# PSUM bank reassignment and rescheduling around the last two batches: transposes of batch 14, and Gram, attention outputs and means of batch 15

A Trainium2 kernel in raw Bass, reviewed for correctness before it was run.

## The reference

~~~python
import numpy as np
import jax
import jax.numpy as jnp
def _softmax(x, axis=-1):
    return jax.nn.softmax(x, axis=axis)
def _gelu(x):
    return jax.nn.gelu(x, approximate=True)
def _silu(x):
    return jax.nn.silu(x)
def _sigmoid(x):
    return jax.nn.sigmoid(x)
def _layernorm(x, axis=-1, eps=1e-05):
    m = jnp.mean(x, axis=axis, keepdims=True)
    v = jnp.var(x, axis=axis, keepdims=True)
    return (x - m) / jnp.sqrt(v + eps)
def _scatter_add(tgt, idx, src, axis=0):
    return tgt.at[idx].add(src)
def _segment_sum(src, seg, n):
    return jax.ops.segment_sum(src, seg, n)
kernel_name = 'mk_decoder_postln_d1_seqx_r2_14f615'
def setup_inputs(seed: int=0):
    np.random.seed(seed)
    _w = jnp.asarray
    def _rec_inputs():
        import jax
        import jax.numpy as jnp
        _rk = jax.random.key(seed)
        x = -0.000125 + 0.9999 * jax.random.normal(jax.random.fold_in(_rk, 1), (16, 512, 512), jnp.float32)
        _lenS = 512 - jax.random.randint(jax.random.fold_in(_rk, 7), (16,), 0, max(1, 512 // 4) + 1, jnp.int32)
        _lenS2 = 512 - jax.random.randint(jax.random.fold_in(_rk, 8), (16,), 0, max(1, 512 // 4) + 1, jnp.int32)
        _ctx_1024P = jax.random.normal(jax.random.fold_in(_rk, 11), (16, 16, 512), jnp.float32)
        _ctx_1024c = jax.random.dirichlet(jax.random.fold_in(_rk, 511), 0.3 * jnp.ones((16,), jnp.float32), (16, 512))
        _ctx_1024t = jnp.einsum('bsk,bkd->bsd', _ctx_1024c, _ctx_1024P)
        _ctx_1024t = _ctx_1024t * jax.lax.rsqrt(jnp.mean(jnp.square(_ctx_1024t)) + 1e-12) * 0.953939
        ctx_1024 = -1.52775e-05 + 0.999936 * (_ctx_1024t + 0.3 * jax.random.normal(jax.random.fold_in(_rk, 611), (16, 512, 512), jnp.float32))
        return (x, ctx_1024)
    x, ctx_1024 = _rec_inputs()
    def _L0_attn_setup():
        import jax, jax.numpy as jnp
        import numpy as np
        N_EMBD = 512
        N_HEAD = 16
        HEAD_SIZE = N_EMBD // N_HEAD
        B, T = (8, 2048)
        EPS = 0.001
        key = jax.random.key(seed)
        k1, k2, k3 = jax.random.split(key, 3)
        x = jax.random.normal(k1, (B, T, N_EMBD), dtype=jnp.float32)
        Wqkv = jax.random.normal(k2, (3 * N_EMBD, N_EMBD), dtype=jnp.float32) * 0.02
        bqkv = jnp.zeros((3 * N_EMBD,), dtype=jnp.float32)
        Wproj = jax.random.normal(k3, (N_EMBD, N_EMBD), dtype=jnp.float32) * 0.02
        bproj = jnp.zeros((N_EMBD,), dtype=jnp.float32)
        scale = jnp.asarray(1.0 / np.sqrt(HEAD_SIZE), dtype=jnp.float32)
        return {'x': x, 'Wqkv': Wqkv, 'bqkv': bqkv, 'Wproj': Wproj, 'bproj': bproj, 'scale': scale}
    _L0_attn_all = _L0_attn_setup()
    _L0_attn_in = {k: v for k, v in _L0_attn_all.items() if k in ('Wqkv', 'bqkv', 'Wproj', 'bproj', 'scale')}
    del _L0_attn_all
    def _L0_xattn_setup():
        import jax, jax.numpy as jnp
        import numpy as np
        N_HEADS = 4
        IN_FEATURES = 512
        def _channel_attention(qm, km, vm, scale):
            b, n, c = qm.shape
            d = c // N_HEADS
            qh = qm.reshape(b, n, N_HEADS, d).transpose(0, 2, 3, 1)
            kh = km.reshape(b, n, N_HEADS, d).transpose(0, 2, 3, 1)
            vh = vm.reshape(b, n, N_HEADS, d).transpose(0, 2, 3, 1)
            scores = jnp.einsum('bhdn,bhen->bhde', qh, kh) * scale
            attn = jax.nn.softmax(scores, axis=-1)
            out = jnp.einsum('bhde,bhen->bhdn', attn, vh)
            return out.transpose(0, 3, 1, 2).reshape(b, n, c)
        key = jax.random.key(seed)
        ks = jax.random.split(key, 20)
        B, HW, C = (2, 8192, 512)
        inp = {'q': jax.random.normal(ks[0], (B, HW, C), dtype=jnp.float32), 'k': jax.random.normal(ks[1], (B, HW, C), dtype=jnp.float32), 'v': jax.random.normal(ks[2], (B, HW, C), dtype=jnp.float32)}
        names = ['wqg', 'bqg', 'wkg', 'bkg', 'wvg', 'bvg', 'wql', 'bql', 'wkl', 'bkl', 'wvl', 'bvl', 'wp', 'bp']
        for i, n in enumerate(names):
            inp[n] = jax.random.normal(ks[3 + i], (C,), dtype=jnp.float32)
        return inp
    _L0_xattn_all = _L0_xattn_setup()
    _L0_xattn_in = {k: v for k, v in _L0_xattn_all.items() if k in ('wqg', 'bqg', 'wkg', 'bkg', 'wvg', 'bvg', 'wql', 'bql', 'wkl', 'bkl', 'wvl', 'bvl', 'wp', 'bp')}
    del _L0_xattn_all
    def _L0_ffn_setup():
        import jax, jax.numpy as jnp
        import numpy as np
        D_MODEL = 512
        D_FF = 2048
        NUM_EXPERTS = 8
        B, N = (16, 512)
        key = jax.random.key(seed)
        ks = jax.random.split(key, 7)
        s_in = 1.0 / np.sqrt(D_MODEL)
        s_ff = 1.0 / np.sqrt(D_FF)
        return {'x': jax.random.normal(ks[0], (B, N, D_MODEL), dtype=jnp.float32), 'Wr': jax.random.uniform(ks[1], (D_MODEL, NUM_EXPERTS), jnp.float32, -s_in, s_in), 'br': jax.random.uniform(ks[2], (NUM_EXPERTS,), jnp.float32, -s_in, s_in), 'W1': jax.random.uniform(ks[3], (NUM_EXPERTS, D_MODEL, D_FF), jnp.float32, -s_in, s_in), 'b1': jax.random.uniform(ks[4], (NUM_EXPERTS, D_FF), jnp.float32, -s_in, s_in), 'W2': jax.random.uniform(ks[5], (NUM_EXPERTS, D_FF, D_MODEL), jnp.float32, -s_ff, s_ff), 'b2': jax.random.uniform(ks[6], (NUM_EXPERTS, D_MODEL), jnp.float32, -s_ff, s_ff)}
    _L0_ffn_all = _L0_ffn_setup()
    _L0_ffn_in = {k: v for k, v in _L0_ffn_all.items() if k in ('Wr', 'br', 'W1', 'b1', 'W2', 'b2')}
    del _L0_ffn_all
    return {'x': x, 'ctx_1024': ctx_1024, 'L0_attn_Wqkv': _L0_attn_in['Wqkv'], 'L0_attn_bqkv': _L0_attn_in['bqkv'], 'L0_attn_Wproj': _L0_attn_in['Wproj'], 'L0_attn_bproj': _L0_attn_in['bproj'], 'L0_attn_scale': _L0_attn_in['scale'], 'L0_xattn_wqg': _L0_xattn_in['wqg'], 'L0_xattn_bqg': _L0_xattn_in['bqg'], 'L0_xattn_wkg': _L0_xattn_in['wkg'], 'L0_xattn_bkg': _L0_xattn_in['bkg'], 'L0_xattn_wvg': _L0_xattn_in['wvg'], 'L0_xattn_bvg': _L0_xattn_in['bvg'], 'L0_xattn_wql': _L0_xattn_in['wql'], 'L0_xattn_bql': _L0_xattn_in['bql'], 'L0_xattn_wkl': _L0_xattn_in['wkl'], 'L0_xattn_bkl': _L0_xattn_in['bkl'], 'L0_xattn_wvl': _L0_xattn_in['wvl'], 'L0_xattn_bvl': _L0_xattn_in['bvl'], 'L0_xattn_wp': _L0_xattn_in['wp'], 'L0_xattn_bp': _L0_xattn_in['bp'], 'L0_ffn_Wr': _L0_ffn_in['Wr'], 'L0_ffn_br': _L0_ffn_in['br'], 'L0_ffn_W1': _L0_ffn_in['W1'], 'L0_ffn_b1': _L0_ffn_in['b1'], 'L0_ffn_W2': _L0_ffn_in['W2'], 'L0_ffn_b2': _L0_ffn_in['b2']}
def reference(x, ctx_1024, L0_attn_Wqkv, L0_attn_bqkv, L0_attn_Wproj, L0_attn_bproj, L0_attn_scale, L0_xattn_wqg, L0_xattn_bqg, L0_xattn_wkg, L0_xattn_bkg, L0_xattn_wvg, L0_xattn_bvg, L0_xattn_wql, L0_xattn_bql, L0_xattn_wkl, L0_xattn_bkl, L0_xattn_wvl, L0_xattn_bvl, L0_xattn_wp, L0_xattn_bp, L0_ffn_Wr, L0_ffn_br, L0_ffn_W1, L0_ffn_b1, L0_ffn_W2, L0_ffn_b2):
    import jax
    import jax.numpy as jnp
    def _L0_attn_ref(x, Wqkv, bqkv, Wproj, bproj, scale):
        import jax, jax.numpy as jnp
        import numpy as np
        N_EMBD = 512
        N_HEAD = 16
        HEAD_SIZE = N_EMBD // N_HEAD
        B, T = (8, 2048)
        EPS = 0.001
        Bsz, Tlen, C = x.shape
        H, D = (N_HEAD, HEAD_SIZE)
        qkv = jnp.einsum('btc,ec->bte', x, Wqkv) + bqkv
        q, k, v = jnp.split(qkv, 3, axis=-1)
        q = q.reshape(Bsz, Tlen, H, D) * scale
        k = k.reshape(Bsz, Tlen, H, D) * scale
        v = v.reshape(Bsz, Tlen, H, D)
        q = jax.nn.elu(q) + 1.0
        k = jax.nn.elu(k) + 1.0
        kv = k * v
        k_cumsum = jnp.cumsum(k, axis=1)
        kv_cumsum = jnp.cumsum(kv, axis=1)
        denom = jnp.einsum('bthd,bthd->bth', q, k_cumsum)
        denom = jnp.clip(denom, EPS, None)[..., None]
        y = q * kv_cumsum / denom
        y = y.reshape(Bsz, Tlen, C)
        return jnp.einsum('btc,ec->bte', y, Wproj) + bproj
    def _L0_xattn_ref(q, k, v, wqg, bqg, wkg, bkg, wvg, bvg, wql, bql, wkl, bkl, wvl, bvl, wp, bp):
        import jax, jax.numpy as jnp
        import numpy as np
        N_HEADS = 4
        IN_FEATURES = 512
        def _channel_attention(qm, km, vm, scale):
            b, n, c = qm.shape
            d = c // N_HEADS
            qh = qm.reshape(b, n, N_HEADS, d).transpose(0, 2, 3, 1)
            kh = km.reshape(b, n, N_HEADS, d).transpose(0, 2, 3, 1)
            vh = vm.reshape(b, n, N_HEADS, d).transpose(0, 2, 3, 1)
            scores = jnp.einsum('bhdn,bhen->bhde', qh, kh) * scale
            attn = jax.nn.softmax(scores, axis=-1)
            out = jnp.einsum('bhde,bhen->bhdn', attn, vh)
            return out.transpose(0, 3, 1, 2).reshape(b, n, c)
        scale = IN_FEATURES ** (-0.5)
        att_global = _channel_attention(q * wqg + bqg, k * wkg + bkg, v * wvg + bvg, scale)
        att_local = _channel_attention(q * wql + bql, k * wkl + bkl, v * wvl + bvl, scale)
        att = att_global + att_local
        return 2.0 * att * wp + bp
    def _L0_ffn_ref(x, Wr, br, W1, b1, W2, b2):
        import jax, jax.numpy as jnp
        import numpy as np
        D_MODEL = 512
        D_FF = 2048
        NUM_EXPERTS = 8
        B, N = (16, 512)
        scores = jnp.einsum('bh,he->be', x.mean(axis=1), Wr) + br
        top1 = jnp.argmax(scores, axis=-1)
        w1 = W1[top1]
        c1 = b1[top1]
        w2 = W2[top1]
        c2 = b2[top1]
        h = jax.nn.relu(jnp.einsum('bnh,bhf->bnf', x, w1) + c1[:, None, :])
        out = jnp.einsum('bnf,bfh->bnh', h, w2) + c2[:, None, :]
        return out
    x = _layernorm(x + _L0_attn_ref(x, L0_attn_Wqkv, L0_attn_bqkv, L0_attn_Wproj, L0_attn_bproj, L0_attn_scale), axis=-1)
    x = _layernorm(x + _L0_xattn_ref(x, ctx_1024, ctx_1024, L0_xattn_wqg, L0_xattn_bqg, L0_xattn_wkg, L0_xattn_bkg, L0_xattn_wvg, L0_xattn_bvg, L0_xattn_wql, L0_xattn_bql, L0_xattn_wkl, L0_xattn_bkl, L0_xattn_wvl, L0_xattn_bvl, L0_xattn_wp, L0_xattn_bp), axis=-1)
    x = _layernorm(x + _L0_ffn_ref(x, L0_ffn_Wr, L0_ffn_br, L0_ffn_W1, L0_ffn_b1, L0_ffn_W2, L0_ffn_b2), axis=-1)
    return x
_drawn_inputs = setup_inputs
def setup_inputs(seed=0):
    import zlib
    import numpy as np
    out = dict(_drawn_inputs(seed))
    spreads = {'L0_attn_bqkv': (0.0, 0.8), 'L0_attn_bproj': (0.0, 0.1)}
    factors = {'L0_attn_Wqkv': 8.0, 'L0_attn_Wproj': 8.0, 'L0_ffn_b1': 5.453, 'L0_ffn_b2': 4.437}
    for name, (base, spread) in spreads.items():
        noise = np.random.default_rng([zlib.crc32(name.encode()), seed]).standard_normal(out[name].shape)
        drawn = base * np.exp(spread * noise) if base else spread * noise
        out[name] = jnp.asarray(drawn.astype(out[name].dtype))
    for name, factor in factors.items():
        out[name] = (out[name] * factor).astype(out[name].dtype)
    return out
~~~

## The kernel before

This version passed the check below.

Parts that the change does not touch are left out, as marked.

~~~python
import numpy as np
import concourse.bass as bass
from concourse import mybir
from contextlib import ExitStack
F32 = mybir.dt.float32
F32R = mybir.dt.float32r
U32 = mybir.dt.uint32
ALU = mybir.AluOpType
ACT = mybir.ActivationFunctionType
AX = mybir.AxisListType
P = 128
NB = 16
T = 512
C = 512
CC = C // P
TT = T // P
HD = 32
NH = C // HD
XH = 4
DFF = 2048
FC = DFF // P
NE = 8
SEG = P // TT
SUM = 32
EPS_DEN = 0.001
EPS_LN = 1e-05
XSCALE = float(C) ** -0.5
HALVES = 2 * FC
JOBS = 3 * CC
NQ = 3
NR = 2
NW = 4
NX = 3
EARLY = 6
AHEAD = 8
LAST = FC - 4
WITH_SUMS = range(2, NB)
SEVEN = range(4, NB)
RING = 4
Q = C // 2
A11, A12, A22, S1, S2, S3, S4 = range(7)
LEFT = (A11, A12, A22, S2, S1, S3, S4)
B11, B21, T4, T2, T1, T3, B22 = range(7)
PRODUCTS = ((0, 1), (2,), (3, 4), (5, 6))
RINGS = (14, 15, 16, 17)
PREP = {"load": (2, 17), "combine T1": (2, 20), "load B22": (2, 21), "combine T2": (2, 24), "hi T1": (2, 26), "lo T1": (2, 27), "store T1": (2, 29),
# ... lines 47 to 49 left out
LOGITS_BY_DMA = range(2, NB - 1)
BY_DMA = range(2, NB - 1)
# ... lines 52 to 70 left out
JOB = [plan(*p) for p in ((0, 0, -12, -13), (1, 1, -10, -11), (2, 3, -5, -11), (4, 5, -3, -9), (5, 7, -1, -8), (6, 8, 0, -6), (10, 11, 2, 6), (11, 12, 2, 7), (12, 13, 4, 8), (14, 15, 5, 9), (15, 16, 8, 12), (16, 17, 9, 13))]
SPLIT_1 = plan(-1, 16)
LOAD_X = plan(17)
LOAD_CTXT = plan(18)
LOAD_XT = plan(20, 20, -11)
LOAD_CTX = plan(25, 23, 23)
DEN = plan(19, 17, 18)
RALL = plan(20, 18)
SPREAD = plan(21, 20, 21, 22)
HIGH = plan(22, 20, 21, 23)
LOW = plan(23, 21, 23, 25)
PROJECT = plan(25, 23, 25, 26)
CTX_SUM = plan(26, 25, 26, 27)
SPLIT_X = plan(29, 28, -6, 30)
NORM_1 = plan(31, 29, 30, 32)
GRAM = plan(33)
SCORES = plan(34, 33)
CTX_ROW = plan(35, 33, 36)
KEEP_CSUM = plan(28)
LOAD_CSUM = plan(31)
X_SUM = plan(36, 34, 37)
EXPS = plan(39, 36, 40)
WEIGH = plan(40, 37, 43)
TURN = plan(43, 41, 46)
KEEP_CONST = plan(42)
LOAD_CONST = plan(45)
ADD_CONST = plan(47)
CONST = plan(44, 43, 47)
ATTEND = plan(45, 43, 48)
NORM_2 = plan(51, 51, 53)
MEAN = plan(54, 53, 57)
LOGITS = plan(56)
GATHER = plan(56)
ROUTE = plan(56, 54, 59)
CHOOSE = plan(57, 57, 58)
FFN = plan(64, 62)
def build(nc, d, out):
    wq_dram = nc.dram_tensor("wq_scratch", [JOBS, P, 2 * CC * P], F32, kind="Internal").ap()
    wp_dram = nc.dram_tensor("wp_scratch", [7, P, 2, 2, Q], F32, kind="Internal").ap()
    csum_dram = nc.dram_tensor("csum_scratch", [NB, C], F32, kind="Internal").ap()
    const_dram = nc.dram_tensor("const_scratch", [NB, C], F32, kind="Internal").ap()
    with ExitStack() as ctx:
        def sb(name, shape, dt=F32):
            return ctx.enter_context(nc.sbuf_tensor(name, shape, dt))
        def sem(name):
            return ctx.enter_context(nc.semaphore(name))
# ... lines 117 to 130 left out
        X = [sb(f"x{n}", [P, TT, C]) for n in range(NX)]
# ... lines 132 to 137 left out
        WKG, BKG, WKL, BKL, WVG, BVG, WVL, BVL = range(8)
# ... lines 139 to 148 left out
        WQG, BQG, WQL, BQL, WP, BP = range(6)
# ... lines 150 to 170 left out
        M0, M1, M2, H_PS = (ctx.enter_context(nc.psum_tensor(n, [P, 512], F32)) for n in ("m0", "m1", "m2", "h_ps"))
        acc = [ctx.enter_context(nc.psum_tensor(f"acc{t}", [P, C], F32)) for t in range(TT)]
        AB = [M0, M1]
# ... lines 174 to 225 left out
        JOB_MM = (k_mm, v_mm, q_mm)
# ... lines 227 to 248 left out
        def raw_sum(b):
            return halves({S1: k_sum, S2: kv_sum, S3: e_f, S4: q}[b][:, :])
        def product_bank(o):
            return (M0, M1, M2)[o % 3]
        def by_column(row):
            return row.rearrange("(h p) -> p h", h=XH)
        def bank(a, j):
            return (acc if a == 1 or a == 2 and j < EARLY else AB)[j % 2]
        def out_bank(c, t):
            return (acc[2], acc[3], H_PS, M2)[t] if c == 0 else M2
        def tr_bank(b, j):
            return (M2, acc[2], acc[3], M0)[j] if b == 0 else (M2, M0, M1, M2)[j]
        def row_bank(c):
            return H_PS[:, :].rearrange("p (h e) -> p h e", h=XH) if c == 0 else by_head
        def ahead(a, j, t):
            return a == 1 and CC * j + t < AHEAD
        def tiles(x):
            return x.rearrange("p (t e) -> p t e", e=P)
        def tiles_of_two(x):
            return x.rearrange("p k (t e) -> p k t e", e=P)
        def numer(a):
            return X[NX - 1][:, :, :].rearrange("p c (t e) -> p c t e", e=P) if a == 1 else y
        def quarter_y(a, k, n):
            return numer(a)[:, 2 * k:2 * k + 2, 2 * n:2 * n + 2, :]
        def sums_copied(c):
            return c + 1 if c < WITH_SUMS.start else 2 * (c + 1) - WITH_SUMS.start
        def gram_out(c, h):
            if c not in WITH_SUMS:
                return by_head[:, h, :]
            return M2[:, h * (P + 1):h * (P + 1) + P + 1] if h < XH - 1 else H_PS[:, 0:P + 1]
        def qk(a):
            return raw[:, :, :].rearrange("p r (s n) -> p (r s) n", s=2) if a == 1 else xT_raw
        def y_hi(a):
            return x2T_hi if a == 1 else xT_hi
        def y_lo(a):
            return x2T_lo if a == 1 else xT_lo
        def context(c):
            return X[NX - 1][:, :, :].rearrange("p t (h e) -> p t h e", h=XH) if c == 1 else ctx_tok
        def staged(j):
# ... lines 288 to 301 left out
        MADE = 11
# ... lines 303 to 459 left out
        def _(pool):
# ... lines 461 to 507 left out
            def mix(i, h):
# ... lines 509 to 531 left out
                for t in range(TT):
                    if (c := at(i, h, ADD_CONST + t)) is not None and c in BY_DMA:
                        pool.wait_ge(const_in, 16 * (c - BY_DMA.start + 1))
                        pool.wait_ge(res2_done, TT * c + t + 1)
                        pool.tensor_tensor(X[c % NX][:, t, :], X[c % NX][:, t, :], const_b[:, :], ALU.add).then_inc(x1c_done, 1)
                if (c := at(i, h, CONST + 1)) is not None and c > 0 and c not in BY_DMA:
                    pool.wait_ge(kb_done, rank(c))
# ... lines 539 to 541 left out
                    for t in range(TT):
                        pool.tensor_tensor(X[c % NX][:, t, :], X[c % NX][:, t, :], const_b[:, :], ALU.add).then_inc(x1c_done, 1)
                if (a := at(i, h, LOAD_X + 1)) is not None:
                    pool.wait_ge(xtok_in, 16 * a + 16)
                    pool.dma_start(X[a % NX][:, :, :], d["b_proj"].broadcast_to([P, TT, C]), accum_op=ALU.add).then_inc(xb_done, 16)
                if (c := at(i, h, NORM_2)) is not None:
                    rstd_of(1, c)
                    pool.wait_ge(x2_done, TT * c + TT)
                    if c in WITH_SUMS:
                        pool.wait_ge(part_done, c)
                    else:
                        pool.wait_ge(sx_mm, c + 1)
                    if c > 0:
                        tile_sum(c, x2sum_done)
                if (a := at(i, h, CTX_SUM + 1)) is not None and a not in BY_DMA:
                    pool.wait_ge(csum_done, XH * a + XH)
                    if a == 1:
                        pool.wait_ge(out_mm, TT)
                    if a > 1:
                        pool.wait_ge(kb_mm, rank(a) - 1)
                    if a > 0:
                        pool.wait_ge(diag2_done, rank(a))
# ... lines 564 to 566 left out
                if (a := at(i, h, PROJECT + 2)) is not None and a in SEVEN:
                    pool.wait_ge(add_done, 7 * before(a) + 5)
                    pool.tensor_tensor(quarter(X[a % NX], 0, 1), quarter(X[a % NX], 0, 1), halves(mix_b), ALU.add).then_inc(late_done, 1)
                if (a := at(i, h, PROJECT + 3)) is not None and a in SEVEN:
                    pool.wait_ge(add_done, 7 * before(a) + 7)
                    for n in range(2):
                        pool.tensor_tensor(quarter(X[a % NX], 1, n), quarter(X[a % NX], 1, n), halves(mix_a), ALU.add).then_inc(late_done, 1)
                if (a := at(i, h, NORM_1)) is not None:
                    rstd_of(0, a)
# ... lines 576 to 579 left out
        def _(act):
            def split_job(j):
                act.wait_ge(w_in[j], 16)
                act.activation(held(j)[:, 0:C], staged(j), ACT.Copy).then_inc(wqhi_done, 1)
            def feature(a, cc, n):
                mm, done, col = ((k_mm, ek_done, CC + cc), (q_mm, eq_done, cc))[n]
# ... lines 586 to 623 left out
            def prepare(i, h):
                for n, (what, summed) in enumerate((("hi T1", mix_b), ("hi T2", mix_a), ("hi T4", mix_b), ("hi T3", mix_a))):
                    if now(i, h, what):
                        act.wait_ge(t_done, n + 1)
                        if n > 0:
                            act.wait_ge(wp_st, 16 * (6 + 2 * n))
                        act.activation(diag_hi, summed, ACT.Copy).then_inc(wphi_done, 1)
            def exps(c, v):
                act.wait_ge(nmax_done, 2 * c + v + 1)
# ... lines 633 to 637 left out
            def split_x2(b, j):
# ... lines 639 to 641 left out
                if (due := upto(b - 1, FC, FC)) is not None:
                    act.wait_ge(up_mm, due)
                act.activation(x2T_hi[:, j, :], tr_bank(b, j)[:, :], ACT.Copy).then_inc(x2hi_done, 1)
            def split_w(g):
                act.wait_ge(we_in[g % NR], 16 * (g // NR) + 16)
                if g >= NW:
                    act.wait_ge(down_mm, g - NW + 1)
                elif g == 0:
                    act.wait_ge(q_mm, 2 * CC)
                    for n in range(NQ):
                        act.wait_ge(wq_st[n], 16 * CC)
                act.activation(we_hi[:, g % NW, :], raw[:, g % NR, :], ACT.Copy).then_inc(whi_done, 1)
            def hidden(b, f):
                n = FC * b + f
# ... lines 656 to 658 left out
                if n >= 2:
                    act.wait_ge(hlo_done, n - 1)
                act.activation(hid[:, f % 2, :], up_bank(b, f)[:, :], ACT.Relu, bias=b1[:, b % 2, f:f + 1]).then_inc(h_done, 1)
                act.wait_ge(h_done, n + 1)
                if b == NB - 1 and f >= LAST:
                    act.wait_ge(proj_mm, NB * TT)
                elif n >= 2:
                    act.wait_ge(down_mm, n - 1)
                act.activation(h_part(h_hi, xT_hi, b, f), hid[:, f % 2, :], ACT.Copy).then_inc(hhi_done, 1)
            def mix(i, h):
                if (b := at(i, h, FFN)) is not None:
                    split_x2(b, 3)
                if (c := at(i, h, SCORES)) is not None and c in WITH_SUMS:
                    act.wait_ge(sc_done, 12 * c + 2)
                    act.wait_ge(sq_done, 3 * c - 1)
                    act.activation(s_x[:, 0:XH - 1], M2[:, 0:(XH - 1) * (P + 1)].rearrange("p (h e) -> p h e", h=XH - 1)[:, :, P], ACT.Copy).then_inc(sx_done, 1)
                    act.activation(s_x[:, XH - 1:XH], H_PS[:, P:P + 1], ACT.Copy).then_inc(sx_done, 1)
                for j, slot in enumerate(JOB):
                    if (a := at(i, h, slot)) is not None:
                        if a == 0 and 1 <= j <= JOBS - NQ:
                            split_job(j + NQ - 1)
                        if j % 3 != 1:
                            feature(a, j // 3, j % 3 // 2)
                if (c := at(i, h, KEEP_CSUM)) is not None and c in BY_DMA:
                    act.wait_ge(csum_done, XH * c + XH)
                    act.dma_start(by_column(csum_dram[c]), c_col[:, :], allow_slow_non_contiguous=True).then_inc(csum_st, 16)
                if (c := at(i, h, LOAD_CSUM)) is not None and c in BY_DMA:
                    act.wait_ge(csum_st, 16 * (c - BY_DMA.start + 1))
                    act.wait_ge(sc_done, 12 * (c - 1) + 4)
                    if c - 1 in LOGITS_BY_DMA:
                        act.wait_ge(part_done, c)
# ... lines 690 to 699 left out
                if (c := at(i, h, CTX_ROW)) is not None and c not in BY_DMA:
                    act.wait_ge(c_mm, rank(c) + 1)
                    if (due := upto(c - 1, 12, 4)) is not None:
                        act.wait_ge(sc_done, due)
                    act.activation(c_sb[:, :, :], row_bank(c), ACT.Copy).then_inc(cb_done, 1)
                if (c := at(i, h, X_SUM)) is not None and c not in WITH_SUMS:
                    act.wait_ge(sx_mm, c + 1)
                    if (due := upto(c - 1, 3, 2)) is not None:
                        act.wait_ge(sq_done, due)
                    act.activation(s_x[:, :], col_ps[:, :, 0], ACT.Copy).then_inc(sx_done, 1)
                for v in range(2):
                    if (c := at(i, h, EXPS + v)) is not None:
# ... lines 712 to 751 left out
                if (a := at(i, h, PROJECT)) is not None and a in SEVEN:
# ... lines 753 to 757 left out
                    else:
                        act.wait_ge(wplo_done, 5)
                    act.activation(mix_a, product_bank(0)[:, :], ACT.Copy).then_inc(p1_done, 1)
                prepare(i, h)
                if (a := at(i, h, CTX_SUM)) is not None:
# ... lines 763 to 772 left out
                        act.activation(const_b[:, :], ctx_T[:, hd, :], ACT.Copy,
                                       accum_out=c_col[:, hd:hd + 1]).then_inc(csum_done, 1)
                if at(i, h, SPLIT_1) == 0:
                    act.wait_ge(xT1_in, 32)
                    act.activation(x2T_hi[:, 0:2, :], hid[:, :, :], ACT.Copy).then_inc(xhi_done, 1)
                    act.activation(x2T_hi[:, 2:4, :], x1_rest, ACT.Copy).then_inc(xhi_done, 1)
                if (a := at(i, h, SPLIT_X)) is not None and a > 0 and inside(a + 1):
                    split_x(a + 1)
                if (c := at(i, h, FFN - 1)) is not None:
                    for j in range(3):
                        split_x2(c, j)
                if (a := at(i, h, NORM_1)) is not None:
                    normalise(0, a)
                if (e := at(i, h, GATHER)) is not None and e in LOGITS_BY_DMA:
                    act.wait_ge(part_done, e + 1)
                    if e > LOGITS_BY_DMA.start:
                        act.wait_ge(lsum_done, e - LOGITS_BY_DMA.start)
                    act.dma_start(logit_row, part_logits[:, 0:1], allow_slow_non_contiguous=True).then_inc(parts_in, 16)
            for t in range(CC):
                act.wait_ge(xT0_in[t], 16)
                act.activation(xT_hi[:, t, :], xT_raw[:, t, :], ACT.Copy).then_inc(xhi_done, 1)
                if t == 0:
                    split_job(0)
# ... lines 796 to 808 left out
        def _(dve):
# ... lines 810 to 955 left out
            def moments(n, b, tiles=range(TT)):
# ... lines 957 to 964 left out
                dve.tensor_scalar(var_e[:, n, some], mv[:, n, some, 1], EPS_LN, None, ALU.add).then_inc(ve_done[n], 1)
                dve.tensor_scalar(neg_m[:, n, some], mv[:, n, some, 0], -1.0, None, ALU.mult).then_inc(nm_done[n], 1)
            def normalise_rest(n):
                dve.wait_ge(shift_done[n], 1)
                for t in range(2, TT):
                    dve.tensor_scalar(X[0][:, t, :], X[0][:, t, :], rstd[:, n, t:t + 1], shift[:, n, t:t + 1],
                                      ALU.mult, ALU.add).then_inc((x1_done, x2_done)[n], 1)
            def residual1(a, t):
                dve.wait_ge(proj_mm, TT * a + t + 1)
# ... lines 974 to 976 left out
            def residual2(c, t):
# ... lines 978 to 980 left out
                x = X[c % NX][:, t, :]
                dve.tensor_tensor(x, out_bank(c, t)[:, :], x, ALU.add).then_inc(res2_done, 1)
            def residual3(z, t):
                if t < TT - 1:
# ... lines 985 to 994 left out
            def scores_inner(c):
                dve.wait_ge(g_mm, c + 1)
                if (due := upto(c - 1, 4 * XH, 4 * XH)) is not None:
                    dve.wait_ge(av_done, due)
                for v, wqv in enumerate((WQG, WQL)):
                    if c in WITH_SUMS:
                        some = XH - 1
                        dve.tensor_tensor(s_a[:, v, 0:some, :], M2[:, 0:some * (P + 1)].rearrange("p (h e) -> p h e", h=some)[:, :, 0:P],
                                          cols[:, wqv, 0:some].unsqueeze(2).broadcast_to([P, some, P]), ALU.mult)
                        dve.tensor_scalar(s_a[:, v, some, :], H_PS[:, 0:P], cols[:, wqv, some:XH], None, ALU.mult).then_inc(sc_done, 1)
                        continue
                    dve.tensor_tensor(s_a[:, v, :, :], by_head, per_channel(cols[:, wqv, :]), ALU.mult).then_inc(sc_done, 1)
            def scores_ctx(c):
                if c not in BY_DMA:
                    dve.wait_ge(cb_done, rank(c) + 1)
                else:
                    dve.wait_ge(csum_in, 16 * (c - BY_DMA.start + 1))
                for v, bq in enumerate((BQG, BQL)):
                    dve.tensor_tensor(a_v[:, v, :, :], c_sb[:, :, :], per_channel(cols[:, bq, :]), ALU.mult).then_inc(sc_done, 1)
                dve.wait_ge(sc_done, 12 * c + 4)
                for v in range(2):
                    dve.tensor_tensor(s_a[:, v, :, :], s_a[:, v, :, :], a_v[:, v, :, :], ALU.add).then_inc(sc_done, 1)
                for v, wk in enumerate((WKG, WKL)):
                    dve.wait_ge(sc_done, 12 * c + 5 + v)
                    dve.tensor_tensor(s_a[:, v, :, :], s_a[:, v, :, :], row(wk), ALU.mult).then_inc(sc_done, 1)
            def token_sums(c):
                dve.wait_ge(sx_done, sums_copied(c))
                dve.tensor_tensor(s_q[:, 0, :], s_x[:, :], cols[:, WQG, :], ALU.mult).then_inc(sq_done, 1)
                dve.tensor_tensor(s_q[:, 1, :], s_x[:, :], cols[:, WQL, :], ALU.mult).then_inc(sq_done, 1)
                dve.wait_ge(sq_done, 3 * c + 2)
                dve.tensor_tensor(s_q[:, :, :], s_q[:, :, :], nbq[:, :, :], ALU.add).then_inc(sq_done, 1)
            def scores_bias(c):
                dve.wait_ge(sq_done, 3 * c + 3)
                dve.wait_ge(sc_done, 12 * c + 6)
                for v, bk in enumerate((BKG, BKL)):
                    dve.tensor_tensor(a_v[:, v, :, :], row(bk), per_channel(s_q[:, v, :]), ALU.mult).then_inc(sc_done, 1)
            def scores_max(c):
                for v in range(2):
                    dve.wait_ge(sc_done, 12 * c + 9 + v)
                    dve.tensor_tensor(s_a[:, v, :, :], s_a[:, v, :, :], a_v[:, v, :, :], ALU.add).then_inc(sc_done, 1)
                for v in range(2):
                    dve.wait_ge(sc_done, 12 * c + 11 + v)
                    dve.reduce_max(neg_max[:, v, :], s_a[:, v, :, :], AX.X).then_inc(max_done, 1)
                for v in range(2):
                    dve.wait_ge(max_done, 2 * c + v + 1)
                    dve.tensor_scalar(neg_scaled[:, v, :], neg_max[:, v, :], -XSCALE, None, ALU.mult).then_inc(nmax_done, 1)
            def weigh(c, v):
                dve.wait_ge(exp_done, 2 * XH * c + (v + 1) * XH)
# ... lines 1043 to 1120 left out
            def split_x2(b, j):
                dve.wait_ge(x2hi_done, CC * b + j + 1)
                if (due := upto(b - 1, FC, FC)) is not None:
                    dve.wait_ge(up_mm, due)
                dve.tensor_tensor(x2T_lo[:, j, :], tr_bank(b, j)[:, :], x2T_hi[:, j, :].bitcast(F32), ALU.subtract).then_inc(x2lo_done, 1)
            def split_w(g):
                dve.wait_ge(whi_done, g + 1)
# ... lines 1128 to 1130 left out
            def hidden(b, f):
                n = FC * b + f
                dve.wait_ge(hhi_done, n + 1)
                if b == NB - 1 and f >= LAST:
                    dve.wait_ge(proj_mm, NB * TT)
                elif n >= 2:
                    dve.wait_ge(down_mm, n - 1)
                dve.tensor_tensor(h_part(h_lo, xT_lo, b, f), hid[:, f % 2, :], h_part(h_hi, xT_hi, b, f).bitcast(F32), ALU.subtract).then_inc(hlo_done, 1)
            def mix(i, h):
                if (b := at(i, h, FFN)) is not None:
                    split_x2(b, 3)
                if at(i, h, SCORES) == 0:
                    dve.wait_ge(consts_in, 16 * 4)
                    dve.wait_ge(masks_done, 3)
                    dve.reduce_sum(expert_sum[:, :], ident[:, :].rearrange("p (s r) -> p r s", s=CC)[:, 0:NE, :],
                                   AX.X).then_inc(experts_done, 1)
                for j, slot in enumerate(JOB):
                    if (a := at(i, h, slot)) is not None:
                        if a == 0 and 1 <= j <= JOBS - NQ:
# ... lines 1150 to 1247 left out
                    dve.wait_ge(xhi_done, CC + 1)
                    dve.tensor_tensor(x2T_lo[:, 0:2, :], hid[:, :, :], x2T_hi[:, 0:2, :].bitcast(F32), ALU.subtract).then_inc(xlo_done, 1)
                if at(i, h, NORM_1) == 0:
                    normalise_rest(0)
                if at(i, h, NORM_2) == 0:
                    normalise_rest(1)
                if (a := at(i, h, SPLIT_X + 1)) is not None and a > 0 and inside(a + 1):
                    split_x(a + 1)
                if (c := at(i, h, FFN - 1)) is not None:
                    for j in range(3):
                        split_x2(c, j)
            for t in range(CC):
                dve.wait_ge(xhi_done, t + 1)
                dve.tensor_tensor(xT_lo[:, t, :], xT_raw[:, t, :], xT_hi[:, t, :].bitcast(F32), ALU.subtract).then_inc(xlo_done, 1)
                if t == 0:
                    split_job(0)
            split_job(1)
            split_job(2)
            dve.wait_ge(small_in, 16 * 3)
            dve.tensor_scalar(sb_qkv[:, :], b_qkv[:, :], scale[:, 0:1], None, ALU.mult).then_inc(preset, 1)
            dve.tensor_scalar(nbq[:, 0, :], cols[:, BQG, :], float(T), None, ALU.mult).then_inc(preset, 1)
            dve.tensor_scalar(nbq[:, 1, :], cols[:, BQL, :], float(T), None, ALU.mult).then_inc(preset, 1)
            dve.tensor_scalar(wp2[:, :], cols[:, WP, :], 2.0, None, ALU.mult).then_inc(preset, 1)
            dve.wait_ge(made, MADE)
            dve.reduce_sum(low_rows[:, :], low_set[:, :], AX.X).then_inc(preset, 1)
# ... lines 1273 to 1293 left out
        def _(pe):
# ... lines 1295 to 1366 left out
            def product(a, o):
# ... lines 1368 to 1373 left out
                if o == 2:
                    pe.wait_ge(res2_done, TT * a)
                if o == 3:
                    pe.wait_ge(p1_done, k + 1)
# ... lines 1378 to 1391 left out
            def gram(c):
                pe.wait_ge(x1_done, TT * c + TT)
                pe.wait_ge(ctx_in, 16 * c + 16)
                if (due := upto(c - 1, TT, TT)) is not None:
                    pe.wait_ge(res2_done, due)
                if (due := upto(c - 1, CC, CC)) is not None:
                    pe.wait_ge(x2lo_done, due)
                if c in WITH_SUMS:
                    pe.wait_ge(made, MADE + 1)
                    pe.wait_ge(h_done, FC * (c - 1) + 1)
                wide = P + 1 if c in WITH_SUMS else P
                for h in range(XH):
                    hs = slice(h * P, h * P + P)
                    for t in range(TT):
                        last = pe.matmul(gram_out(c, h), X[c % NX][:, t, hs], context(c)[:, t, h, 0:wide], start=(t == 0), stop=(t == TT - 1))
                last.then_inc(g_mm, 1)
            def ctx_sums(c):
                pe.wait_ge(diag_done, rank(c) + 1)
                if c > 0:
                    pe.wait_ge(sc_done, 12 * c + 2)
                pe.matmul(row_bank(c), ones_r[:, :], diag[:, 0, :, :], start=True, stop=False)
                pe.matmul(row_bank(c), ones_r[:, :], diag[:, 1, :, :], start=False, stop=True).then_inc(c_mm, 1)
            def x_sums(c):
# ... lines 1415 to 1418 left out
                if c == 0 or c in BY_DMA:
                    pe.wait_ge(sc_done, 12 * c + 2)
                if c not in BY_DMA:
                    pe.wait_ge(cb_done, rank(c) + 1)
                for h in range(XH):
                    for t in range(TT if c == 0 else 1):
                        for k in range(0, P, SEG):
                            ks = slice(h * P + k, h * P + k + SEG)
                            last = pe.matmul(col_ps[k:k + SEG, h, :], X[0][:, t, ks] if c == 0 else x_sum[:, ks], ones[:, 0:SUM],
                                             start=(t == 0), stop=(c > 0 or t == TT - 1))
                last.then_inc(sx_mm, 1)
            def means(e):
                pe.wait_ge(res2_done, TT * e + TT)
                if e > 0:
                    pe.wait_ge(x2sum_done, (TT - 1) * e)
                for t in range(TT if e == 0 else 1):
                    if e == 0:
                        pe.wait_ge(x2_done, t + 1)
                    for j in range(CC):
                        js = slice(j * P, j * P + P)
                        last = pe.matmul(mean_ps[j * SEG:j * SEG + SEG, :], ones[:, 0:SEG], X[0][:, t, js] if e == 0 else x_sum[:, js],
                                         start=(t == 0), stop=(t == TT - 1 or e > 0))
                last.then_inc(mean_mm, 1)
            def route(e):
                if e == 0:
                    pe.wait_ge(experts_done, 1)
                pe.wait_ge(part_done, e + 1)
                pe.matmul(route_ps, part_logits[:, :], expert_sum[:, :], start=True, stop=True).then_inc(route_mm, 1)
            def attention_T(c):
                pe.wait_ge(asum_done, c + 1)
                pe.wait_ge(sx_done, sums_copied(c))
                for h in range(XH):
                    last = pe.transpose(M2[:, h * P:h * P + P], a_v[:, 0, h, :], ident[:, :])
# ... lines 1452 to 1457 left out
                pe.wait_ge(diag2_done, rank(c) + 1)
                pe.wait_ge(aT_done, c + 1)
                constant_rows(c, 0).then_inc(kb_mm, 1)
            def attend(c, t):
                if t == 0:
                    pe.wait_ge(aT_done, c + 1)
                    pe.wait_ge(ctxT_in, 16 * c + 16)
                    if c > 0 and c not in BY_DMA:
                        pe.wait_ge(kb_done, rank(c))
                elif c > 0:
                    pe.wait_ge(res2_done, TT * c + t)
                ps = out_bank(c, t)
                for h in range(XH):
                    last = pe.matmul(ps[:, h * P:h * P + P], ctx_T[:, h, t * P:t * P + P], aT[:, h, :], start=(c > 0 or h == 0),
                                     stop=(c > 0))
                if c == 0:
                    if t == 0:
                        pe.wait_ge(diag2_done, 1)
                    last = constant_rows(c, t)
                last.then_inc(out_mm, 1)
            def transpose_x2(b, j):
                if j == 0:
                    pe.wait_ge(x2_done, TT * b + TT)
                    if b not in LOGITS_BY_DMA:
                        pe.wait_ge(logit_done, b + 1)
                if b == 0 and j == 3:
                    pe.wait_ge(res1_done, 2 * TT)
                if j == 0 and b + 1 in SEVEN:
                    pe.wait_ge(add_done, 7 * before(b + 1) + 7)
                if b > 0 and j in (1, 2):
                    if (due := upto(b + 1, TT, TT + 1 - j)) is not None:
                        pe.wait_ge(res1_done, due)
                if b > 0 and j == 3:
                    pe.wait_ge(x2lo_done, CC * b + 1)
                for t in range(TT):
                    last = pe.transpose(tr_bank(b, j)[:, t * P:t * P + P], X[b % NX][:, t, j * P:j * P + P], ident[:, :])
                last.then_inc(tr_mm, 1)
            def up(b, f):
                g = FC * b + f
                pe.wait_ge(whi_done, g + 1)
                pe.wait_ge(wlo_done, g + 1)
                if b == NB - 1 and f > LAST:
                    pe.wait_ge(x2lo_done, CC * NB)
                elif g > 1:
                    pe.wait_ge(h_done, g - (g == 2))
                if g == 1:
                    pe.wait_ge(x2lo_done, 3)
                if f == 1 and b + 1 in WITH_SUMS:
                    pe.wait_ge(sx_done, sums_copied(b + 1))
                ps = up_bank(b, f)[:, :]
                for j in range(CC):
                    js = slice(j * P, j * P + P)
                    if f == 0:
                        pe.wait_ge(x2lo_done, CC * b + j + 1)
                    pe.matmul(ps, we_hi[:, g % NW, js], x2T_hi[:, j, :], start=(j == 0), stop=False)
                    pe.matmul(ps, we_hi[:, g % NW, js], x2T_lo[:, j, :], start=False, stop=False)
                    last = pe.matmul(ps, we_lo[:, g % NW, js], x2T_hi[:, j, :], start=False, stop=(j == CC - 1))
                last.then_inc(up_mm, 1)
            def down(b, f):
                g = FC * b + f
                pe.wait_ge(hhi_done, g + 1)
                pe.wait_ge(hlo_done, g + 1)
                for t in range(TT):
                    ts = slice(t * P, t * P + P)
                    if f == 0:
# ... lines 1523 to 1528 left out
                        if b == 0 and t > 1:
                            pe.wait_ge(x2lo_done, t)
                        if b == 0 and t == 3:
                            pe.wait_ge(h_done, 2)
                    for n, (hx, wx) in enumerate(((h_hi, we_hi), (h_hi, we_lo), (h_lo, we_hi))):
                        last = pe.matmul(acc[t][:, :], hx[:, f % 2, ts], wx[:, g % NW, C:], start=(f == 0 and n == 0),
# ... lines 1535 to 1544 left out
                    if t == 0:
                        pe.wait_ge(hhi_done, g + 1)
                        pe.wait_ge(hlo_done, g + 1)
                    for n, (hx, wx) in enumerate(((xT_hi, we_hi), (xT_hi, we_lo), (xT_lo, we_hi))):
                        last = pe.matmul(acc[t][:, :], hx[:, f - LAST, ts], wx[:, g % NW, C:], start=False,
                                         stop=(f == FC - 1 and n == 2))
                    if f == FC - 1:
                        last.then_inc(acc_mm if t < TT - 1 else down_mm, 1)
            def mix(i, h):
                if (b := at(i, h, FFN)) is not None:
                    transpose_x2(b, 3)
                for j, slot in enumerate(JOB):
                    if (a := at(i, h, slot)) is not None:
                        qkv(a, j // 3, j % 3)
                if (c := at(i, h, GRAM)) is not None:
                    gram(c)
                if (c := at(i, h, CTX_ROW)) is not None and c not in BY_DMA:
                    ctx_sums(c)
                if (c := at(i, h, X_SUM)) is not None and c not in WITH_SUMS:
# ... lines 1564 to 1583 left out
                for n in range(2):
                    if (a := at(i, h, SPREAD + n)) is not None:
                        spread_reciprocal(a, 2 * n)
                        spread_reciprocal(a, 2 * n + 1)
                if (c := at(i, h, MEAN)) is not None and c not in LOGITS_BY_DMA:
                    means(c)
                if (c := at(i, h, ROUTE)) is not None and c not in LOGITS_BY_DMA:
                    route(c)
                if (c := at(i, h, FFN - 1)) is not None:
                    for j in range(3):
                        transpose_x2(c, j)
                for t in range(TT):
                    if (a := at(i, h, PROJECT + t)) is not None and a not in SEVEN:
                        project(a, t)
                for t, some in enumerate(PRODUCTS):
                    if (a := at(i, h, PROJECT - 1 + t)) is not None and a in SEVEN:
                        for o in some:
                            product(a, o)
            pe.wait_ge(made, 2)
# ... lines 1603 to 1619 left out
def kernel(**inputs):
# ... lines 1621 to 1637 left out
    laid = {
# ... lines 1639 to 1652 left out
        "wr_by_block": np.tile(g["L0_ffn_Wr"].reshape(C // 32, 32, NE).transpose(1, 2, 0), (P // 32, 1, 1)),
# ... lines 1654 to 1659 left out
    for name, a in laid.items():
        a = np.ascontiguousarray(a)
        arrays[f"in_{name}"] = a
        d[name] = nc.dram_tensor(f"in_{name}", a.shape, mybir.dt.from_np(a.dtype), kind="ExternalInput").ap()
    out = nc.dram_tensor("out_dram", (NB, P, TT, C), F32, kind="ExternalOutput").ap()
# ... lines 1665 to 1669 left out
~~~

## The change

Near the end of the run no later batch needs banks M0 and M1 for its projections, so the last batches can spread over more PSUM. Batch 14 puts its four transposes in four different banks, with H_PS as the fourth, and issues and splits all four in the slot `FFN - 1`. Batch 15 puts the fourth head of its Gram matrix in M0, so it no longer waits on the feed-forward's use of H_PS. It also rotates its attention outputs over M2, M0 and M1, and takes its means directly from the normalised tiles instead of from a GpSimd tile sum.

~~~diff
--- before.py
+++ after.py
@@ -33,8 +33,9 @@
 NX = 3
 EARLY = 6
 AHEAD = 8
 LAST = FC - 4
+UNFILLED = NB - 2
 WITH_SUMS = range(2, NB)
 SEVEN = range(4, NB)
 RING = 4
 Q = C // 2
@@ -254,10 +255,14 @@
             return row.rearrange("(h p) -> p h", h=XH)
         def bank(a, j):
             return (acc if a == 1 or a == 2 and j < EARLY else AB)[j % 2]
         def out_bank(c, t):
+            if c == NB - 1:
+                return (M2, M0, M1, M2)[t]
             return (acc[2], acc[3], H_PS, M2)[t] if c == 0 else M2
         def tr_bank(b, j):
+            if b == UNFILLED:
+                return (M2, M0, M1, H_PS)[j]
             return (M2, acc[2], acc[3], M0)[j] if b == 0 else (M2, M0, M1, M2)[j]
         def row_bank(c):
             return H_PS[:, :].rearrange("p (h e) -> p h e", h=XH) if c == 0 else by_head
         def ahead(a, j, t):
@@ -274,9 +279,11 @@
             return c + 1 if c < WITH_SUMS.start else 2 * (c + 1) - WITH_SUMS.start
         def gram_out(c, h):
             if c not in WITH_SUMS:
                 return by_head[:, h, :]
-            return M2[:, h * (P + 1):h * (P + 1) + P + 1] if h < XH - 1 else H_PS[:, 0:P + 1]
+            return M2[:, h * (P + 1):h * (P + 1) + P + 1] if h < XH - 1 else fourth(c)[:, 0:P + 1]
+        def fourth(c):
+            return M0 if c == NB - 1 else H_PS
         def qk(a):
             return raw[:, :, :].rearrange("p r (s n) -> p (r s) n", s=2) if a == 1 else xT_raw
         def y_hi(a):
             return x2T_hi if a == 1 else xT_hi
@@ -550,9 +557,9 @@
                     if c in WITH_SUMS:
                         pool.wait_ge(part_done, c)
                     else:
                         pool.wait_ge(sx_mm, c + 1)
-                    if c > 0:
+                    if 0 < c < NB - 1:
                         tile_sum(c, x2sum_done)
                 if (a := at(i, h, CTX_SUM + 1)) is not None and a not in BY_DMA:
                     pool.wait_ge(csum_done, XH * a + XH)
                     if a == 1:
@@ -665,15 +672,15 @@
                 elif n >= 2:
                     act.wait_ge(down_mm, n - 1)
                 act.activation(h_part(h_hi, xT_hi, b, f), hid[:, f % 2, :], ACT.Copy).then_inc(hhi_done, 1)
             def mix(i, h):
-                if (b := at(i, h, FFN)) is not None:
+                if (b := at(i, h, FFN)) is not None and b != UNFILLED:
                     split_x2(b, 3)
                 if (c := at(i, h, SCORES)) is not None and c in WITH_SUMS:
                     act.wait_ge(sc_done, 12 * c + 2)
                     act.wait_ge(sq_done, 3 * c - 1)
                     act.activation(s_x[:, 0:XH - 1], M2[:, 0:(XH - 1) * (P + 1)].rearrange("p (h e) -> p h e", h=XH - 1)[:, :, P], ACT.Copy).then_inc(sx_done, 1)
-                    act.activation(s_x[:, XH - 1:XH], H_PS[:, P:P + 1], ACT.Copy).then_inc(sx_done, 1)
+                    act.activation(s_x[:, XH - 1:XH], fourth(c)[:, P:P + 1], ACT.Copy).then_inc(sx_done, 1)
                 for j, slot in enumerate(JOB):
                     if (a := at(i, h, slot)) is not None:
                         if a == 0 and 1 <= j <= JOBS - NQ:
                             split_job(j + NQ - 1)
@@ -778,9 +785,9 @@
                     act.activation(x2T_hi[:, 2:4, :], x1_rest, ACT.Copy).then_inc(xhi_done, 1)
                 if (a := at(i, h, SPLIT_X)) is not None and a > 0 and inside(a + 1):
                     split_x(a + 1)
                 if (c := at(i, h, FFN - 1)) is not None:
-                    for j in range(3):
+                    for j in range(CC if c == UNFILLED else 3):
                         split_x2(c, j)
                 if (a := at(i, h, NORM_1)) is not None:
                     normalise(0, a)
                 if (e := at(i, h, GATHER)) is not None and e in LOGITS_BY_DMA:
@@ -1000,9 +1007,9 @@
                     if c in WITH_SUMS:
                         some = XH - 1
                         dve.tensor_tensor(s_a[:, v, 0:some, :], M2[:, 0:some * (P + 1)].rearrange("p (h e) -> p h e", h=some)[:, :, 0:P],
                                           cols[:, wqv, 0:some].unsqueeze(2).broadcast_to([P, some, P]), ALU.mult)
-                        dve.tensor_scalar(s_a[:, v, some, :], H_PS[:, 0:P], cols[:, wqv, some:XH], None, ALU.mult).then_inc(sc_done, 1)
+                        dve.tensor_scalar(s_a[:, v, some, :], fourth(c)[:, 0:P], cols[:, wqv, some:XH], None, ALU.mult).then_inc(sc_done, 1)
                         continue
                     dve.tensor_tensor(s_a[:, v, :, :], by_head, per_channel(cols[:, wqv, :]), ALU.mult).then_inc(sc_done, 1)
             def scores_ctx(c):
                 if c not in BY_DMA:
@@ -1136,9 +1143,9 @@
                 elif n >= 2:
                     dve.wait_ge(down_mm, n - 1)
                 dve.tensor_tensor(h_part(h_lo, xT_lo, b, f), hid[:, f % 2, :], h_part(h_hi, xT_hi, b, f).bitcast(F32), ALU.subtract).then_inc(hlo_done, 1)
             def mix(i, h):
-                if (b := at(i, h, FFN)) is not None:
+                if (b := at(i, h, FFN)) is not None and b != UNFILLED:
                     split_x2(b, 3)
                 if at(i, h, SCORES) == 0:
                     dve.wait_ge(consts_in, 16 * 4)
                     dve.wait_ge(masks_done, 3)
@@ -1253,9 +1260,9 @@
                     normalise_rest(1)
                 if (a := at(i, h, SPLIT_X + 1)) is not None and a > 0 and inside(a + 1):
                     split_x(a + 1)
                 if (c := at(i, h, FFN - 1)) is not None:
-                    for j in range(3):
+                    for j in range(CC if c == UNFILLED else 3):
                         split_x2(c, j)
             for t in range(CC):
                 dve.wait_ge(xhi_done, t + 1)
                 dve.tensor_tensor(xT_lo[:, t, :], xT_raw[:, t, :], xT_hi[:, t, :].bitcast(F32), ALU.subtract).then_inc(xlo_done, 1)
@@ -1397,9 +1404,10 @@
                 if (due := upto(c - 1, CC, CC)) is not None:
                     pe.wait_ge(x2lo_done, due)
                 if c in WITH_SUMS:
                     pe.wait_ge(made, MADE + 1)
-                    pe.wait_ge(h_done, FC * (c - 1) + 1)
+                    if c < NB - 1:
+                        pe.wait_ge(h_done, FC * (c - 1) + 1)
                 wide = P + 1 if c in WITH_SUMS else P
                 for h in range(XH):
                     hs = slice(h * P, h * P + P)
                     for t in range(TT):
@@ -1428,17 +1436,18 @@
                                              start=(t == 0), stop=(c > 0 or t == TT - 1))
                 last.then_inc(sx_mm, 1)
             def means(e):
                 pe.wait_ge(res2_done, TT * e + TT)
-                if e > 0:
+                by_tile = e in (0, NB - 1)
+                if not by_tile:
                     pe.wait_ge(x2sum_done, (TT - 1) * e)
-                for t in range(TT if e == 0 else 1):
-                    if e == 0:
-                        pe.wait_ge(x2_done, t + 1)
+                for t in range(TT if by_tile else 1):
+                    if by_tile:
+                        pe.wait_ge(x2_done, TT * e + t + 1)
                     for j in range(CC):
                         js = slice(j * P, j * P + P)
-                        last = pe.matmul(mean_ps[j * SEG:j * SEG + SEG, :], ones[:, 0:SEG], X[0][:, t, js] if e == 0 else x_sum[:, js],
-                                         start=(t == 0), stop=(t == TT - 1 or e > 0))
+                        last = pe.matmul(mean_ps[j * SEG:j * SEG + SEG, :], ones[:, 0:SEG], X[e % NX][:, t, js] if by_tile else x_sum[:, js],
+                                         start=(t == 0), stop=(t == TT - 1 or not by_tile))
                 last.then_inc(mean_mm, 1)
             def route(e):
                 if e == 0:
                     pe.wait_ge(experts_done, 1)
@@ -1463,8 +1472,11 @@
                     pe.wait_ge(aT_done, c + 1)
                     pe.wait_ge(ctxT_in, 16 * c + 16)
                     if c > 0 and c not in BY_DMA:
                         pe.wait_ge(kb_done, rank(c))
+                elif c == NB - 1:
+                    if t == 3:
+                        pe.wait_ge(res2_done, TT * c + 1)
                 elif c > 0:
                     pe.wait_ge(res2_done, TT * c + t)
                 ps = out_bank(c, t)
                 for h in range(XH):
@@ -1486,9 +1498,11 @@
                     pe.wait_ge(add_done, 7 * before(b + 1) + 7)
                 if b > 0 and j in (1, 2):
                     if (due := upto(b + 1, TT, TT + 1 - j)) is not None:
                         pe.wait_ge(res1_done, due)
-                if b > 0 and j == 3:
+                if b == UNFILLED and j == 3:
+                    pe.wait_ge(h_done, FC * b)
+                elif b > 0 and j == 3:
                     pe.wait_ge(x2lo_done, CC * b + 1)
                 for t in range(TT):
                     last = pe.transpose(tr_bank(b, j)[:, t * P:t * P + P], X[b % NX][:, t, j * P:j * P + P], ident[:, :])
                 last.then_inc(tr_mm, 1)
@@ -1501,15 +1515,15 @@
                 elif g > 1:
                     pe.wait_ge(h_done, g - (g == 2))
                 if g == 1:
                     pe.wait_ge(x2lo_done, 3)
-                if f == 1 and b + 1 in WITH_SUMS:
+                if f == 1 and b + 1 in WITH_SUMS and b + 1 < NB - 1:
                     pe.wait_ge(sx_done, sums_copied(b + 1))
                 ps = up_bank(b, f)[:, :]
                 for j in range(CC):
                     js = slice(j * P, j * P + P)
                     if f == 0:
-                        pe.wait_ge(x2lo_done, CC * b + j + 1)
+                        pe.wait_ge(x2lo_done, CC * b + (CC if b == UNFILLED else j + 1))
                     pe.matmul(ps, we_hi[:, g % NW, js], x2T_hi[:, j, :], start=(j == 0), stop=False)
                     pe.matmul(ps, we_hi[:, g % NW, js], x2T_lo[:, j, :], start=False, stop=False)
                     last = pe.matmul(ps, we_lo[:, g % NW, js], x2T_hi[:, j, :], start=False, stop=(j == CC - 1))
                 last.then_inc(up_mm, 1)
@@ -1550,9 +1564,9 @@
                                          stop=(f == FC - 1 and n == 2))
                     if f == FC - 1:
                         last.then_inc(acc_mm if t < TT - 1 else down_mm, 1)
             def mix(i, h):
-                if (b := at(i, h, FFN)) is not None:
+                if (b := at(i, h, FFN)) is not None and b != UNFILLED:
                     transpose_x2(b, 3)
                 for j, slot in enumerate(JOB):
                     if (a := at(i, h, slot)) is not None:
                         qkv(a, j // 3, j % 3)
@@ -1589,9 +1603,9 @@
                     means(c)
                 if (c := at(i, h, ROUTE)) is not None and c not in LOGITS_BY_DMA:
                     route(c)
                 if (c := at(i, h, FFN - 1)) is not None:
-                    for j in range(3):
+                    for j in range(CC if c == UNFILLED else 3):
                         transpose_x2(c, j)
                 for t in range(TT):
                     if (a := at(i, h, PROJECT + t)) is not None and a not in SEVEN:
                         project(a, t)
~~~

## The check

The check is the build for the chip, then a run in the instruction-level simulator with its race detector on. The run must end, and the outputs must be finite and agree with the reference within bounds. The ways it can end:

A. it passes
B. a data race: two accesses to the same memory (SBUF, PSUM or DRAM) that nothing orders, a PSUM bank conflict among them
C. a semaphore race: a wait that different increments can meet, or an increment or clear that is not ordered with a wait and can change what the wait sees
D. deadlock or hang: instructions wait on each other for ever, whether the build finds the cycle, the simulator stops, or the run times out
E. NaN or inf turns up in an output or on the way
F. wrong values: finite, but they differ from the reference by more than the check allows
G. a read of memory that was never written or still holds another tile's data, or an access out of bounds
H. the build refuses the kernel: no space, an operand or instruction that the hardware rules do not allow, or a check of the builder such as low-precision accumulation
I. the chip stops the program with an error

## The review, before the run

**Batch 14's fourth transpose (least trusted).** `tr_bank(14, 3)` is now H_PS, and the transpose waits `pe.wait_ge(h_done, FC * b)`, which is 224. The last of those increments comes from `hidden(13, 15)` on ACT, which needs `up(13, 15)` on PE. The transpose has also moved from slot FFN (62) to slot `FFN - 1` (61). The main loops are not shown, so the order must come from waits in the passing version.

- `GRAM = plan(33)`, so `gram(b+1)` is issued at time 65+32b. It waited `h_done, FC * (c - 1) + 1`, so `up(b, 0)` precedes it.
- `up(b, 1)` waited `sx_done, sums_copied(b + 1)`, which depends on that Gram. So on PE `up(b, 1)` follows the mix at time 65+32b.
- HALVES is 2·FC, two half slots per f. `up(b, 15)` is therefore 28 halves later and follows the mix at time 93+32b.
- Slot 61 of batch b+1 is 61+32(b+1) = 93+32b, exactly that mix.

So PE reaches `transpose_x2(14, 3)` before it has issued `up(13, 15)`. It then waits for an `h_done` value that only `up(13, 15)` can bring about. PE issues in order, so this never resolves.

The old placement fits the same order. `transpose_x2(b, 3)` at slot 62 waited for `x2lo_done`, which needs ACT's split, which waits `up_mm` ≥ FC·b. So `up(b-1, 15)` lay before mix 62, but nothing needed it before mix 61.

**The same cycle on ACT.** The `sx_done` copies sit in the SCORES slot, `plan(34, 33)`, also h = 1 for these batches. `hidden(b, 1)` must follow them, so by the same spacing `hidden(13, 15)` follows ACT's mix at h = 29. That mix now holds `split_x2(14, 3)`, which needs the transpose that waits for `hidden(13, 15)`. Even earlier, `split_x2(14, 0)` waits for `up_mm` ≥ 224, which PE cannot deliver. DVE stalls behind `x2hi_done`.

The one escape is a loop that does not place `up` and `hidden` evenly, two halves per f, or that calls them inside `mix`.

**Checked and found safe if execution got past that point:**
- H_PS after the transposes: `up(14, 0)` waits for all four splits through `CC if b == UNFILLED`, so no write lands on an unread transpose.
- Gram of batch 15 in M0: `x2lo_done` ≥ 60 covers the ACT and DVE reads of the old transposes. Dropping the `h_done` wait and the `sx_done` wait in `up(14, 1)` is consistent, since H_PS is no longer used there.
- All three uses of the fourth head (the matmul, the DVE multiply and the ACT copy) go through `fourth(c)`.
- `attend(15, t)`: M0's readers are finished through `sx_done` and the softmax chain to `aT_done`. M1 is free by the Gram's `x2lo_done` wait. The reuse of M2 at t = 3 waits `res2_done, TT * c + 1`.
- `means(15)`: `X[e % NX]` is X[0]. Each quadrant accumulates four tiles with start at t = 0 and stop at t = 3. Skipping the last `tile_sum` leaves no visible waiter short. If two engines increment `x2_done`, the per-tile thresholds are a small doubt.
- Counts of `tr_mm`, `x2hi_done` and `x2lo_done` remain four per batch, in j order.
- Shapes: a 129-column Gram slice fits M0's 512. No dtype changes.
- Numerics: summing tiles by PE instead of by GpSimd changes only rounding.

Chances: A 18%, B 5%, C 2%, D 70%, E 1%, F 2%, G 1%, H 1%, I 0%.

Forecast: D

## The result

The version failed with a data race.

~~~text
PsumBankConflict: PSUM bank conflict (core 0): Activation READ(m2) and the earlier PE WRITE(m2) both use PSUM bank 2, partitions 0-31, and nothing orders them: the earlier instruction is PE instruction #10169 and engine Activation is only synchronized with PE instructions through #10143. Two engines may not access one 2048-byte PSUM bank within the same 32-partition quadrant at the same time, reads included and whether or not their bytes overlap (here partitions 0-127 on PE and 0-127 on Activation): the bank is one single-ported RAM per partition and the hardware does not arbitrate. On trn2 the NEFF runs to completion and NRT reports TRAINIUM_NC_ERROR_TYPE_PSUM_COLLISION (NRT_EXEC_COMPLETED_WITH_ERR, code 1004), a colliding read can return corrupted data and a colliding Activation or DVE write is mostly dropped; measured for every pairing of a PE write, an Activation read or write and a DVE read or write in one block, clean across quadrants and across banks. Order the two with a semaphore wait, or put them on different banks. (neuron-cc's scheduler fences such pairs, in a pass concourse does not run; Tile serializes the accesses to each PSUM bank.)
Prior Instruction I-28021 :  PE Matmult out=[dt.float32@m2_set:[[512, 128], [1, 512]]] in=[dt.float32r@diag_set+512:[[1024, 128], [1, 512]], dt.float32r@ones_r_set:[[128, 128], [1, 128]]] start_tensor_calc=False stop_tensor_calc=True tile_size=(128, 128) tile_position=(0, 0)  update:S[c_mm]++1
Current Instruction I-7775 : ACT Activation wait:S[sq_done]>=44 out=[dt.float32@s_x_set:[[4, 128], [1, 3]]] in=[dt.float32@m2_set+128:[[512, 128], [129, 3]], 0, 1, 0] func=ActivationFunctionType.Copy  update:S[sx_done]++1
~~~

## The repair

A later version passed the same check. Against the failing version:

~~~diff
--- before.py
+++ after.py
@@ -1409,18 +1409,20 @@
                         pe.wait_ge(h_done, FC * (c - 1) + 1)
                 wide = P + 1 if c in WITH_SUMS else P
                 for h in range(XH):
                     hs = slice(h * P, h * P + P)
                     for t in range(TT):
                         last = pe.matmul(gram_out(c, h), X[c % NX][:, t, hs], context(c)[:, t, h, 0:wide], start=(t == 0), stop=(t == TT - 1))
                 last.then_inc(g_mm, 1)
             def ctx_sums(c):
                 pe.wait_ge(diag_done, rank(c) + 1)
+                if c in WITH_SUMS:
+                    pe.wait_ge(sx_done, sums_copied(c))
                 if c > 0:
                     pe.wait_ge(sc_done, 12 * c + 2)
                 pe.matmul(row_bank(c), ones_r[:, :], diag[:, 0, :, :], start=True, stop=False)
                 pe.matmul(row_bank(c), ones_r[:, :], diag[:, 1, :, :], start=False, stop=True).then_inc(c_mm, 1)
             def x_sums(c):
                 if c == 0:
                     pe.wait_ge(x1_done, TT)
                 else:
                     pe.wait_ge(xsum_done, (TT - 1) * c)
~~~

## Why

**The two accesses.** `act.activation(s_x[:, 0:XH - 1], M2...)` waits for `sc_done` ≥ 12c + 2 and `sq_done` ≥ 3c − 1. The message shows `S[sq_done]>=44`, and 3·15 − 1 = 44, so this is batch 15. The source pattern, offset 128 with step 129 and count 3, is the token-sum column of the first three heads of Gram 15, which lie in M2.

The other access has `diag_set+512` and `ones_r` as inputs, 512 columns of M2 as output, and `update:S[c_mm]++1`. That is the second matmul of `ctx_sums`. Batches 2 to 14 are in `BY_DMA` and skip this function. Batch 0 writes H_PS. Batch 1 is ruled out because ACT itself waited on `c_mm` there before copying the row. Only `ctx_sums(15)` remains.

**Why nothing orders them.** Before its matmuls, `ctx_sums(15)` waits for `diag_done` and for `sc_done` ≥ 12·15 + 2 = 182. The second wait covers DVE's two reads of M2 in `scores_inner`. ACT's copy waits for the same value 182, so the same DVE event gates both PE's overwrite and ACT's read and orders neither against the other. In the simulator's order PE wrote first.

**What ordered them before.** `up(14, 1)` waited `pe.wait_ge(sx_done, sums_copied(b + 1))`, and sums_copied(15) = 2·16 − 2 = 30. Both of ACT's copies for batch 15 had to be finished, the M2 one included. The wait stood in front of a feed-forward matmul, but PE issues in order, so it also protected every later M2 write. The change added `and b + 1 < NB - 1`, which drops the wait for batch 15 only. With the fourth head moved to M0, H_PS no longer needed it, but M2 still did.

The PE loop that calls `up` is not printed. That `up(14, 1)` precedes `ctx_sums(15)` is inferred: the earlier version passed, and this is the only `sx_done` wait the change removes. The slots agree, with `GRAM` at 33 and `CTX_ROW` at 35.

`attention_T(15)` has its own `sx_done` wait, but it comes after `ctx_sums(15)` has already written M2.

**The repair.** `if c in WITH_SUMS: pe.wait_ge(sx_done, sums_copied(c))` puts the lost order directly in front of the M2 write. Only batch 15 both reaches this function and lies in `WITH_SUMS`, so the line acts once.

It waits for 30. All increments of `sx_done` add up to 2·1 + 14·2 = 30, so no other increment can satisfy the wait early. The two ACT copies depend on `scores_inner(15)` and `token_sums(14)`, neither of which needs `ctx_sums(15)`, so the line closes no cycle.

This is a cure: the read now finishes before the bank is overwritten. A wait for 29 would cover the M2 copy alone, since the second copy reads M0 (not run).

**Not involved.** The repaired version passed with every other edit unchanged. That covers batch 14's fourth transpose in H_PS with its `h_done` wait, its move to `FFN - 1`, `fourth(c)`, the rotation of `out_bank`, the per-tile `means` and the skipped `tile_sum`.

**Not settled.** The 26 PE instructions from #10144 to #10169 are not assigned to trips here. No run shows what values the failing version would have produced.

## On a chip

Yes, it can do harm. By the Trainium skill's page "PSUM — Partial Sum Buffer", a PE write overlapping a ScalarE read in one bank and quadrant raises `PSUM_COLLISION` and can corrupt the read. By the code, if the copy merely comes after the matmuls, ACT reads context-row data in place of the token sums of three heads, with no collision to report it (not run).

## The review in hindsight

The review read the faulty edit and passed it: "Dropping the `h_done` wait and the `sx_done` wait in `up(14, 1)` is consistent, since H_PS is no longer used there." It assumed that the wait guarded only H_PS. `sums_copied(15)` = 30 counts both ACT copies, and the first reads M2. Listing the later M2 writers would have reached `ctx_sums`, given that `by_head` lies in M2 (its definition is not printed, but the message shows the bank): `BY_DMA` stops at 14, so batch 15 runs it, and its printed waits are only `diag_done` and `sc_done` ≥ 182. The review never mentions `ctx_sums`.

The deadlock forecast is refuted, since the repaired version passed with those lines unchanged. It took the slot as "slot FFN (62)". The printed lines point to `plan(64, 62)` being 64 in general and 62 for batch 0. In the printed lines `SPLIT_1 = plan(-1, 16)` is used only for batch 0. The fourth entries of `JOB` are negative for exactly the first six jobs, which matches `a == 2 and j < EARLY`, so later arguments look like exceptions for batches 0, 1 and 2. `FFN - 1` is then 63, that is 95+32b in the review's count, two halves after the place it gave for `up(b, 15)`. The loops and `plan` are not printed, so the exact order there stays an inference.

## What to carry to other kernels

Before removing a wait because its buffer moved, list every access that its semaphore value covers, and every later instruction on the same in-order engine that relied on it. Here the wait stood before a feed-forward matmul but also ordered a later write to another bank. When a kernel treats its last batch specially, follow the whole path of that batch, since it may be the only one to run a function whose own waits are incomplete. For a PSUM bank, check each access against every access by another engine, by bank and quadrant: a wait on DVE's reads does not by itself order ACT's.
